# A change to a kernel

A Trainium2 kernel in Tile for eight cores. Each change is traced through the code before it is run; then its result is given, and at the end why.

## The inputs

From the reference program:

~~~python
kernel_name = 'mk_conv_attn_hybrid_d2_conv_nhwc96_61e016'
~~~

The reference program's inputs, by name, type and shape, before any split over the cores:

~~~text
x: bfloat16 [32, 56, 56, 96]
L0_conv_ln_w: bfloat16 [96]
L0_conv_ln_b: bfloat16 [96]
L0_conv_w_in: bfloat16 [96, 384]
L0_conv_b_in: bfloat16 [384]
L0_conv_conv_w: bfloat16 [3, 3, 192, 96]
L0_conv_conv_b: bfloat16 [96]
L1_attn_w1: bfloat16 [192, 96]
L1_attn_bn1_gamma: bfloat16 [192]
L1_attn_bn1_beta: bfloat16 [192]
L1_attn_bn1_mean: bfloat16 [192]
L1_attn_bn1_var: bfloat16 [192]
L1_attn_r: bfloat16 [192, 192]
L1_attn_i: bfloat16 [192, 192]
L1_attn_rb: bfloat16 [192]
L1_attn_ib: bfloat16 [192]
L1_attn_w2: bfloat16 [96, 192]
L1_attn_bn2_gamma: bfloat16 [96]
L1_attn_bn2_beta: bfloat16 [96]
L1_attn_bn2_mean: bfloat16 [96]
L1_attn_bn2_var: bfloat16 [96]
L1_ffn_W1: bfloat16 [384, 96]
L1_ffn_b1: bfloat16 [384]
L1_ffn_W2: bfloat16 [96, 384]
L1_ffn_b2: bfloat16 [96]
~~~

## The kernel

This version passes the check below. Parts that the changes do not touch are left out, as marked.

~~~python
import heapq
import random
from types import SimpleNamespace
import numpy as np
import ml_dtypes
from concourse import mybir
from concourse.libnrt import ArmIdentity
from concourse.kernels.custom_comms.operand import get_peer_info
F32 = mybir.dt.float32
F16 = mybir.dt.float16
BF = mybir.dt.bfloat16
U16 = mybir.dt.uint16
I32 = mybir.dt.int32
ACT = mybir.ActivationFunctionType
ALU = mybir.AluOpType
ET = mybir.EngineType
MAGIC = float(1.5 * 2**31)
P = 112
J = 28
C = 96
H = 192
NS = 28
EPS = 1e-5
def input_shard_spec():
    return {"x": (("core_a", "core_b", "hbm"), None, None, None)}
def _dft_tables():
    N = 3136
    bf = ml_dtypes.bfloat16
    y = np.arange(56)
    s = np.arange(28)
    c = np.cos(2 * np.pi * np.outer(y, s) / 56)
# ... lines 32 to 81 left out
NI = 4
T1W = 98
class _Buf:
    def __init__(self, tag, make):
        self.tag, self.make, self.users, self.tile, self.slot = tag, make, 0, None, None
    @property
    def t(self):
        if self.tile is None:
            self.tile = self.make()
        return self.tile
SAME, CROSS = 130.0, 200.0
BOOT = {"D": 3800.0, "P": 6000.0, "A": 2500.0}
class _Op:
    def __init__(self, engs, fn, deps, alloc, bufs, bias, dma, lag):
        self.engs, self.fn, self.deps, self.alloc, self.bufs = engs, fn, deps, alloc, bufs
        self.bias, self.dma, self.lag = bias, dma, lag
        self.start = self.eng = None
class _Sched:
    def __init__(self, caps):
        self.caps, self.ops, self.last, self.readers, self.bias = caps, [], {}, {}, 0
    def buf(self, tag, make):
        return _Buf(tag, make)
    def add(self, engs, fn, r=(), w=(), alloc=(), dma=None, lag=0):
        deps, bufs = set(), []
        me = len(self.ops)
        for k in r:
            if k in self.last:
                deps.add(self.last[k])
        for k in w:
            if k in self.last:
                deps.add(self.last[k])
            deps.update(self.readers.get(k, ()))
        for k in r:
            self.readers.setdefault(k, []).append(me)
        for k in w:
            self.last[k] = me
            self.readers[k] = []
        for k in {id(b): b for b in [(k[0] if isinstance(k, tuple) else k) for k in (*r, *w)] if isinstance(b, _Buf)}.values():
            bufs.append(k)
            k.users += 1
        deps.discard(me)
        self.ops.append(_Op(engs, fn, deps, alloc, bufs, self.bias, dma, lag))
    def run(self, weight, seed, sigma):
        self.weight = weight
        ops, n = self.ops, len(self.ops)
# ... lines 127 to 132 left out
        for i in range(n - 1, -1, -1):
            o = ops[i]
            c = min(c for _, c in o.engs) + o.lag + (2000 + sum(o.dma) if o.dma else 0)
            tail[i] = c + max((tail[s] for s in succ[i]), default=0.0)
        rng = random.Random(seed)
# ... lines 138 to 143 left out
        def ready(o, e):
            return max((done_at[d] + ops[d].lag + (SAME if ops[d].eng == e else CROSS) for d in o.deps), default=0.0)
        while started < n:
            virt, rest = {}, []
            for i in avail:
                o = ops[i]
                if any(len(slots[b.tag]) < sum(c.tag == b.tag for c in o.alloc) for b in o.alloc):
                    rest.append(i)
                    continue
                best = None
                for e, c in o.engs:
                    rt = ready(o, e)
                    at = max(virt.get(e, 0), free.get(e, 0), t, rt)
                    score = at + c + self.weight.get(e, 0.0) * c
                    if best is None or score < best[0]:
                        best = (score, e, c, at, rt)
                _, e, c, at, rt = best
                if o.dma and lanes[len(o.dma) - 1] > t:
                    at = rt = max(at, lanes[len(o.dma) - 1])
                if at > t:
                    if at == rt:
                        heapq.heappush(events, (at, -1, ""))
                    if max(free.get(e, 0), rt) <= t or rt <= max(virt.get(e, 0), free.get(e, 0), t):
                        virt[e] = at + c
                    rest.append(i)
# ... lines 169 to 171 left out
                free[e] = end = t + c
                if o.dma:
                    iss = t
                    for d in o.dma:
                        iss += c / len(o.dma)
                        dfree = max(dfree, iss + 650) + d
                        lanes.pop(0)
# ... lines 179 to 182 left out
                heapq.heappush(events, (free[e], -1, ""))
                heapq.heappush(events, (end + o.lag + SAME, i, ""))
                done_at[i] = end
            avail = rest
# ... lines 187 to 191 left out
            while events and events[0][0] <= t:
# ... lines 193 to 198 left out
                for s in succ[i]:
                    left[s] -= 1
                    if not left[s]:
                        avail.append(s)
                        fresh = True
                for b in ops[i].bufs:
                    b.users -= 1
                    if b.users == 0:
                        heapq.heappush(events, (t + CROSS - SAME, b.slot, b.tag))
            if fresh:
                avail.sort(key=lambda i: -prio[i])
        self.makespan = max(done_at)
        return sorted(range(n), key=lambda i: ops[i].start)
GROUPS = ((0, 16), (16, 12))
BANKS = tuple(range(0, J, 4))
SC = 7
PIECES = [[(0, 28)], [(0, 16), (16, 12)], [(0, 16), (16, 12)], [(0, 12), (12, 8), (20, 8)]]
CAPS = {
    "ps": 8, "xn4": 7, "tT": 3, "hb": 4, "zs": 2, "zl": 3, "zp": 3, "zx": 3, "gt": 10, "us": 2, "ul": 2,
    "yT": 4, "qT": 3, "hh": 3, "f1": 3,
}
VARIANTS = [(4064.31, 8861.0, 0, 1.5, 1, -0.43, 396676, 1000)]
def _act(n, ap=0):
    return 60 + n / 1.2 + 93 * ap
def _d1(n):
    return 75 + n / 0.96
def _d2(n):
    return 75 + n * 0.53
def _d4(n):
    return 75 + n * 0.265
def _pool(n):
    return 110 + n * 1.94
def _pe(cols):
    return 15 + cols * 0.515
SCALE = [("D", _d1(384)), ("P", _pool(384)), ("A", 920.0)]
NORM = [("D", 2 * _d1(384) + 130), ("P", 2 * _pool(384) + 100), ("A", 1280.0)]
EW = [("D", _d2(SC * H)), ("P", _pool(SC * H))]
def _plan(S, K, BIAS, BS, BB):
    def ps32():
        return S.buf("ps", lambda: K.psum(F32))
    def ps16():
        return S.buf("ps", lambda: K.psum(F16))
    def wk(tag, shape, dt, nm=None):
        return S.buf(tag, lambda: K.wk.tile(shape, dt, name=nm or tag, tag=nm or tag, bufs=CAPS[tag]))
    def ring(tag):
        b = S.buf(tag, None)
        b.make = lambda: K.rings[tag][b.slot]
        return b
    def evac(out, in_, n, r, w, relu=False, func=None):
        S.add(
            [("A", _act(n)), ("D", _d1(n) + 10)],
            lambda e: K.copy(e, out(), in_(), relu),
            r=r,
            w=w,
        )
    def stats_ops(i, src, key, tag):
        st, rs = K.small(f"st{tag}{i}", [P, J, 3]), K.small(f"rs{tag}{i}", [P, J])
        for b in BANKS:
            def bn(e, b=b):
                stv = st()[:].rearrange("p (a b) s -> p a (b s)", b=2)
                for a in range(b // 2, b // 2 + 2):
                    K.nc.vector.bn_stats(
                        out=stv[:, a, :], in_=src()[:, 2 * a : 2 * a + 2, 0:C].rearrange("p j c -> p c j")
                    )
            S.add([("D", 540)], bn, r=[(key, b)], w=[("st" + tag, i, b)])
        for g, (j0, n) in enumerate(GROUPS):
            S.add(
                [("D", 1560 + 210 * (tag == "c") + 120 * (tag == "b"))]
                + ([("P", 2800 + 500 * (tag == "c") + 200 * (tag == "b"))] if i or tag != "a" else []),
                lambda e, j0=j0, n=n: K.rsq(e, st(), rs(), j0, n, tag == "c", K.std(i) if tag == "b" else None),
                r=[("st" + tag, i, b) for b in range(j0, j0 + n, 4)],
                w=[("rs" + tag, i, g)],
            )
        return st, rs
    def bc(ap, n):
        return ap.unsqueeze(2).to_broadcast([P, n, C])
    def front(i):
        S.bias = (NI - 1 - i) * BIAS
        xt, hpk = (lambda: K.xt[i]), ("hp", i % 2)
        _, rs1 = stats_ops(i, xt, ("x", i), "a")
        for j0 in BANKS:
            g = 0 if j0 < 16 else 1
            pt, xn = ps16(), wk("xn4", [P, 4, C], F16)
            S.add(
                SCALE,
                lambda e, xn=xn, j0=j0: K.scale(e, xn.t[:], xt(), rs1(), j0, 4),
                r=[("rsa", i, g), (("x", i), j0)],
# ... lines 286 to 302 left out
        S.add(
            [("P", 260)],
            lambda e: K.nc.gpsimd.tensor_copy(K.hp[i % 2][0:C, 29, 2:114:2], K.hp[i % 2][0:C, 1, 3:115:2]),
            r=[(hpk, 0)],
            w=[(hpk, "r")],
        )
        S.add(
            [("P", 260)],
            lambda e: K.nc.gpsimd.tensor_copy(K.hp[i % 2][0:C, 0, 3:115:2], K.hp[i % 2][0:C, 28, 2:114:2]),
            r=[(hpk, 24)],
            w=[(hpk, "l")],
        )
        t1 = lambda: K.t1f(i)[:, :, 0:C]
        for j0 in BANKS:
# ... lines 317 to 334 left out
            S.add(
# ... lines 336 to 338 left out
                ),
                r=[pc] + (["w1T", "w2T", "ab", "fw1T", "fw2T", "fb"] if i > 1 else []),
                w=[(("t1", i), j0)],
            )
# ... lines 343 to 351 left out
        for g, (g0, n) in enumerate(GROUPS):
            zs = wk("zs", [P, 16, H], BF)
            for j0 in range(g0, g0 + n, 4):
                pt, tT, hb = ps16(), ring("tT"), wk("hb", [P, 4, H], BF)
                S.add(
                    [("E", _pe(4 * P))],
# ... lines 358 to 371 left out
                    def proj(e, ph=ph, tT=tT, k=k):
                        for q in range(2):
                            K.nc.tensor.matmul(
                                ph.t[0:P, q * H : (q + 1) * H],
                                lhsT=tT.t[:, (k + q) * P : (k + q + 1) * P],
                                rhs=K.w1T[:],
                                start=True,
                                stop=True,
                            )
# ... lines 381 to 407 left out
            S.add(
# ... lines 409 to 411 left out
                w=[("zd", i, g)],
                dma=[n * 60.0] * 4,
            )
    def spectral(i):
        S.bias = (NI - 1 - i) * BIAS + BS
        for s0 in range(0, NS, SC):
            zl, zp, zx, us = ring("zl"), ring("zp"), wk("zx", [P, SC, H], BF), wk("us", [P, SC, H], BF)
            S.add(
                [("S", 380)],
# ... lines 421 to 423 left out
                alloc=[zl, zx],
                dma=[870.0],
            )
            def load_x(e, zx=zx, s0=s0):
                for h in range(2):
                    K.nc.sync.dma_start(
                        out=zx.t[h * 56 : h * 56 + 56], in_=K.zrows[i][56 - h * 56 : P - h * 56, s0 : s0 + SC, :]
                    )
            S.add([("S", 760)], load_x, r=[("zd", i, 0), ("zd", i, 1), (zl, "slot")], w=[zx], dma=[435.0] * 2)
            def mul(e, t, a):
                K.eng(e).tensor_tensor(
                    out=t.t[0:P], in0=t.t[0:P], in1=K.ab[:, a : a + 1, :].to_broadcast([P, SC, H]), op=ALU.mult
                )
            S.add(EW, lambda e, zl=zl: mul(e, zl, 0), r=["ab"], w=[zl])
            S.add(EW, lambda e, zx=zx: mul(e, zx, 1), r=["ab"], w=[zx])
            o = int(s0 == 0)
            def comb(e, out, a, b, op, o=o):
                K.eng(e).tensor_tensor(out=out.t[0:P, o:], in0=a.t[0:P, o:], in1=b.t[0:P, o:], op=op)
            S.add(EW, lambda e, zl=zl, zx=zx, zp=zp, c=comb: c(e, zp, zl, zx, ALU.add), r=[zl, zx], w=[zp], alloc=[zp])
            S.add(EW, lambda e, zl=zl, zx=zx, c=comb: c(e, zl, zl, zx, ALU.subtract), r=[zx], w=[zl])
            for si in range(0, SC, 2):
                n = min(2, SC - si)
                gts = []
                for k in range(si, si + n):
                    pg, gt = ps32(), wk("gt", [P, 2, H], BF)
                    gts.append(gt)
                    def step2(e, pg=pg, zl=zl, zp=zp, zx=zx, k=k, s=s0 + k):
                        for g in range(2):
                            o = pg.t[0:P, g * H : (g + 1) * H]
                            z = zl if g or not s else zp
                            K.nc.tensor.matmul(o, lhsT=K.s2t[:, s, g, :], rhs=z.t[:, k, :], start=True, stop=s > 0)
                            if not s:
                                K.nc.tensor.matmul(o, lhsT=K.s2x[:, g, :], rhs=zx.t[:, k, :], start=False, stop=True)
# ... lines 457 to 472 left out
                def step3(e, pu=pu, gts=gts, s=s0 + si):
                    for k, gt in enumerate(gts):
                        for g in range(2):
                            K.nc.tensor.matmul(
                                pu.t[0:P, k * H : (k + 1) * H],
                                lhsT=K.s3t[:, s + k, g, :],
                                rhs=gt.t[:, g, :],
                                start=(g == 0),
                                stop=(g == 1),
                            )
# ... lines 483 to 490 left out
            S.add(
# ... lines 492 to 494 left out
                w=[("ud", i, s0)],
                dma=[870.0],
            )
    def back(i):
        S.bias = (NI - 1 - i) * BIAS + BB
        t1 = lambda: K.t1f(i)[:, :, 0:C]
        for g0, n in GROUPS:
            ul = wk("ul", [P, 16, H], BF)
            S.add(
                [("S", 1520)],
# ... lines 505 to 507 left out
                alloc=[ul],
                dma=[n * 60.0] * 4,
            )
            for j0 in range(g0, g0 + n, 4):
# ... lines 512 to 514 left out
                    def step4(e, py=py, ul=ul, o=j0 - g0, hf=hf):
                        for q in range(4):
                            K.nc.tensor.matmul(
                                py.t[0:C, q * P : (q + 1) * P],
                                lhsT=ul.t[:, o + q, hf * C : (hf + 1) * C],
                                rhs=K.d4[:],
                                start=True,
                                stop=True,
                            )
# ... lines 524 to 534 left out
                def outp(e, po=po, yT=yT):
                    for q in range(4):
                        for hf in range(2):
                            K.nc.tensor.matmul(
                                po.t[0:P, q * C : (q + 1) * C],
                                lhsT=yT.t[:, hf, q * P : (q + 1) * P],
                                rhs=K.w2T[:, hf, :],
                                start=(hf == 0),
                                stop=(hf == 1),
                            )
                S.add([("E", _pe(8 * P))], outp, r=[(yT, 0), (yT, 1), "w2T", ("ones", "yT")], w=[po], alloc=[po])
                S.add(
                    [("D", _d1(384))],
                    lambda e, po=po, j0=j0: K.nc.vector.tensor_tensor(
                        out=t1()[:, j0 : j0 + 4, :],
                        in0=t1()[:, j0 : j0 + 4, :],
# ... lines 551 to 557 left out
        for g, (g0, n) in enumerate(GROUPS):
            for j0 in range(g0, g0 + n, 4):
                un = wk("xn4", [P, 4, C], F16)
                S.add(
                    NORM,
# ... lines 563 to 566 left out
                )
                S.add([("D", _d4(384))], lambda e, un=un: K.qmul(un.t[:], un.t[:]), w=[un])
                pt, qT, hh = ps16(), ring("qT"), wk("hh", [128, 3, 4 * P], F16)
                S.add(
                    [("E", _pe(4 * P))],
# ... lines 572 to 577 left out
                for m in range(3):
                    ph = ps32()
                    S.add(
                        [("E", _pe(4 * P))],
                        lambda e, ph=ph, qT=qT, m=m: K.nc.tensor.matmul(
                            ph.t[:, 0 : 4 * P], lhsT=K.fw1T[:, m, :], rhs=qT.t[:], start=True, stop=True
                        ),
                        r=[qT, "fw1T", ("ones", "qT")],
                        w=[ph],
                        alloc=[ph],
                    )
                    evac(lambda hh=hh, m=m: hh.t[:, m, :], lambda ph=ph: ph.t[:, 0 : 4 * P], 4 * P, [ph], [(hh, m)])
                    S.add(
                        [("D", 260), ("P", 1750)],
                        lambda e, hh=hh, m=m: K.eng(e).tensor_scalar(
                            out=hh.t[:, m, :],
                            in0=hh.t[:, m, :],
                            scalar1=K.b1[:, m : m + 1],
                            scalar2=0.0,
                            op0=ALU.add,
# ... lines 598 to 601 left out
                    )
                S.add([("D", _d4(3 * 4 * P))], lambda e, hh=hh: K.qmul(hh.t[:], hh.t[:]), w=[(hh, m) for m in range(3)])
                pf, f1 = ps32(), wk("f1", [P, 4, C], F16)
                def ffn2(e, pf=pf, hh=hh):
                    for q in range(4):
                        for m in range(3):
                            K.nc.tensor.matmul(
                                pf.t[0:P, q * C : (q + 1) * C],
                                lhsT=hh.t[:, m, q * P : (q + 1) * P],
                                rhs=K.fw2T[:, m, :],
                                start=(m == 0),
                                stop=(m == 2),
                            )
                S.add([("E", _pe(12 * P))], ffn2, r=[(hh, m) for m in range(3)] + ["fw2T"], w=[pf], alloc=[pf, f1])
                evac(
                    lambda f1=f1: f1.t[:], lambda pf=pf: pf.t[0:P, 0:384].rearrange("p (j c) -> p j c", c=C), 384, [pf], [f1]
                )
                S.add(
                    [("D", _d2(384)), ("P", _pool(384))],
                    lambda e, f1=f1: K.eng(e).tensor_tensor(
                        out=f1.t[:], in0=f1.t[:], in1=K.b2[:].unsqueeze(1).to_broadcast([P, 4, C]), op=ALU.add
                    ),
                    r=["fb"],
                    w=[f1],
                )
                S.add(
                    [("D", _d2(384)), ("P", _pool(384))],
                    lambda e, f1=f1, j0=j0: K.eng(e).tensor_tensor(
                        out=K.xt[i][:, j0 : j0 + 4, :], in0=f1.t[:], in1=t1()[:, j0 : j0 + 4, :], op=ALU.add
                    ),
                    r=[f1, (("t1", i), j0)],
                    w=[(("x", i), j0)],
                )
        for k, (j0, n) in enumerate(PIECES[i]):
            part = [(("x", i), b) for b in range(j0, j0 + n, 4)]
            S.add([("P", 700)], lambda e, k=k: K.send(i, k), r=part, w=[("sent", i, k)], lag=2500 + n * 270.0)
            S.add([("S", 380)], lambda e, k=k: K.store(i, k), r=part, w=[("out", i, k)], dma=[150 + 88.0 * n])
            S.bias = -1e6 + NI - i
            for lo, hi in ((1, 3), (3, 5), (5, 7), (7, 8)) if n == J else ((1, 4), (4, 8)) if n > 12 else ((1, 8),):
                S.add(
                    [("S", 850.0)],
                    lambda e, k=k, lo=lo, hi=hi: K.collect(i, k, lo, hi),
                    r=[("sent", i, k)],
                    w=[("all", i, k)],
                    dma=[(100 + 65.0 * n) * (hi - lo)],
                )
            S.bias = (NI - 1 - i) * BIAS + BB
    def arrive(key, t):
        S.add([("L" + str(key), 1.0)], lambda e: None, w=[key], lag=t)
    def prep():
        nc, A = K.nc, K.pre
        S.bias = NI * BIAS
        V = None if nc is None else nc.vector
        for i in range(NI):
            for b in BANKS:
                arrive((("x", i), b), (3900, 7700, 14300, 18700)[i])
        for k, t in (
            ("ldc", 8600), ("lde", 9700), ("ldb", 14900), ("lda", 16700), ("ldf", 16700), ("ld1", 12000), ("ld2", 27400), ("ld3", 31600)
        ):
            arrive(k, t)
        S.add([("D", 1150), ("A", 1500)], lambda e: K.copy(e, A.cw16, A.cwb, False), r=["ldc"], w=["cw16"])
        pwt, pb = S.buf("ps", lambda: K.psum(BF)), ps32()
        def tr(e):
            for h in range(2):
                nc.tensor.transpose(pwt.t[0:C, h * C : (h + 1) * C], A.win[:, h * C : (h + 1) * C], A.idb[0:C, 0:C])
        S.add([("E", 250)], tr, r=["ldc"], w=[pwt], alloc=[pwt])
        def lnbm(e):
            for h in range(2):
                nc.tensor.matmul(
                    pb.t[0:C, h : h + 1], lhsT=A.win[:, h * C : (h + 1) * C], rhs=A.lnb, start=True, stop=True
                )
        S.add([("E", 250)], lnbm, r=["ldc"], w=[pb], alloc=[pb])
        def centre(e):
            V = nc.vector
            for h in range(2):
                V.tensor_tensor(out=A.wf[:, h, :], in0=pwt.t[0:C, h * C : (h + 1) * C], in1=A.lnw, op=ALU.mult)
            V.tensor_reduce(out=A.red, in_=A.wf, axis=mybir.AxisListType.X, op=ALU.add)
            V.tensor_scalar(out=A.red, in0=A.red, scalar1=1.0 / C, scalar2=None, op0=ALU.mult)
            for h in range(2):
                V.tensor_scalar(
                    out=A.w16[:, h, 0:C], in0=A.wf[:, h, :], scalar1=A.red[:, h, :], scalar2=None, op0=ALU.subtract
                )
                V.tensor_tensor(out=A.w16[:, h, C : C + 1], in0=pb.t[0:C, h : h + 1], in1=A.bin[:, h : h + 1], op=ALU.add)
# ... lines 685 to 687 left out
            def comp(e, pw=pw, ky=ky):
                for r in range(3):
                    for h in range(2):
                        nc.tensor.matmul(
                            pw.t[0 : C + 1, r * C : (r + 1) * C],
                            lhsT=A.w16[:, h, :],
                            rhs=A.cw16[:, h, ky * 3 + 2 - r, :],
                            start=(h == 0),
                            stop=(h == 1),
                        )
            S.add([("E", 500)], comp, r=["w16", "cw16"], w=[pw], alloc=[pw])
            S.add(
                [("D", 390), ("A", 320)],
                lambda e, pw=pw, ky=ky: K.copy(
                    e, K.wc[0 : C + 1, ky], pw.t[0 : C + 1, 0 : 3 * C].rearrange("p (r c) -> p r c", r=3), False
                ),
                r=[pw],
                w=[("wc", ky)],
            )
        S.add(
            [("D", 170)],
            lambda e: nc.vector.tensor_tensor(
                out=K.wc[C : C + 1, 1, 1, :], in0=K.wc[C : C + 1, 1, 1, :], in1=A.cb, op=ALU.add
            ),
            r=["lde"],
            w=[("wc", 1)],
        )
        def fold(e, pref, np_, nh):
            eng = K.eng(e)
            g, b, m, v, sc, sh, ve, t = (getattr(A, pref + k) for k in ("gamma", "beta", "mean", "var", "sc", "sh", "ve", "t"))
            eng.tensor_scalar(out=ve, in0=v, scalar1=EPS, scalar2=None, op0=ALU.add)
            K.rsqrt(eng, t, sc, ve, 2)
            eng.tensor_tensor(out=sc, in0=sc, in1=g, op=ALU.mult)
            eng.tensor_tensor(out=sh, in0=m, in1=sc, op=ALU.mult)
            eng.tensor_tensor(out=sh, in0=b, in1=sh, op=ALU.subtract)
        S.add([("D", 2500), ("P", 3600)], lambda e: fold(e, "bn1", C, 2), r=["ldb"], w=["bn1"])
        S.add([("D", 2500), ("P", 3600)], lambda e: fold(e, "bn2", C, 1), r=["ldb"], w=["bn2"])
        def w1op(e):
            V = nc.vector
            V.tensor_reduce(out=A.red1, in_=A.w1, axis=mybir.AxisListType.X, op=ALU.add)
            V.tensor_scalar(out=A.red1, in0=A.red1, scalar1=1.0 / C, scalar2=None, op0=ALU.mult)
            for h in range(2):
                V.tensor_scalar(
                    out=A.w1s[:, h, 0:C],
                    in0=A.w1[:, h, :],
                    scalar1=A.red1[:, h, :],
                    scalar2=A.bn1sc[:, h : h + 1],
                    op0=ALU.subtract,
                    op1=ALU.mult,
                )
                V.tensor_copy(A.w1s[:, h, C : C + 1], A.bn1sh[:, h : h + 1])
        S.add([("D", 1200)], w1op, r=["lda", "bn1"], w=["w1s"])
        def w2op(e):
            V = nc.vector
            V.tensor_scalar(out=A.w2s[:, :, 0:C], in0=A.w2, scalar1=A.bn2sc, scalar2=None, op0=ALU.mult)
            V.tensor_copy(A.w2s[:, 0, C : C + 1], A.bn2sh)
            V.memset(A.w2s[:, 1, C : C + 1], 0.0)
        S.add([("D", 500)], w2op, r=["lda", "bn2"], w=["w2s"])
        for src, dst, nm in (("w1s", "w1T", "w1T"), ("w2s", "w2T", "w2T")):
            pt = ps16()
            def trw(e, pt=pt, src=src):
                for h in range(2):
                    nc.tensor.transpose(pt.t[0 : C + 1, h * C : (h + 1) * C], getattr(A, src)[:, h, :], K.id16[0:C, 0:C])
            S.add([("E", 200)], trw, r=[src], w=[pt], alloc=[pt])
            evac(
# ... lines 753 to 772 left out
        S.bias = -50000.0
# ... lines 774 to 781 left out
        S.bias = NI * BIAS
        def quant(e, src, dst):
            nc.vector.tensor_copy(dst, src)
            K.qmul(dst, dst)
        def quantb(e):
            quant(e, A.fb1, A.fb1q)
            nc.vector.tensor_copy(K.b1[:], A.fb1q)
            quant(e, A.fb2, K.b2[:])
        S.add([("D", 500)], lambda e: quant(e, A.fw1, A.fw1q), r=["ldf"], w=["fw1q"])
        S.add([("D", 500)], lambda e: quant(e, A.fw2, A.fw2q), r=["ldf"], w=["fw2q"])
        S.add([("D", 800)], quantb, r=["ldf"], w=["fb"])
        p1, p2 = ps16(), ps16()
        def trf(e):
            for g in range(3):
                nc.tensor.transpose(p1.t[0:C, g * 128 : (g + 1) * 128], A.fw1q[:, g * C : (g + 1) * C], K.id16[:, :])
        def trg(e):
            for g in range(3):
                nc.tensor.transpose(
                    p2.t[:, g * C : (g + 1) * C], A.fw2q[:, g * 128 : (g + 1) * 128], K.id16[0:C, 0:C]
                )
        S.add([("E", 300)], trf, r=["fw1q"], w=[p1], alloc=[p1])
        S.add([("E", 300)], trg, r=["fw2q"], w=[p2], alloc=[p2])
        evac(lambda: K.fw1T[0:C].rearrange("p g c -> p (g c)"), lambda: p1.t[0:C, 0:384], 384, [p1], ["fw1T"])
        evac(lambda: K.fw2T[:].rearrange("p g c -> p (g c)"), lambda: p2.t[:, 0 : 3 * C], 3 * C, [p2], ["fw2T"])
    prep()
    for i in range(NI):
# ... lines 808 to 810 left out
def _best(K):
    best = None
    for bias, bs, bb, wd, wa, wp, seed, sigma in VARIANTS:
        S = _Sched(CAPS)
        _plan(S, K, bias, bs, bb)
        order = S.run({"D": wd, "A": wa, "P": wp}, seed, sigma)
        if best is None or S.makespan < best[0].makespan:
            best = S, order
    return best
def kernel(tc, ins, outs):
    nc = tc.nc
    out = outs[0]
    ins = {k: v[tuple(slice(None) for _ in v.shape)] for k, v in ins.items()}
    x = ins["x"]
    assert x.shape[0] == NI
    l2p = {ArmIdentity(k, n=128).logical: ArmIdentity(k, n=128).pa for k in range(128)}
    d1n, d4n, s2n, s2xn, s3n = _dft_tables()
    d1d = nc.inline_tensor(d1n, name="dft1")
    d4d = nc.inline_tensor(d4n, name="dft4")
    s2d = nc.inline_tensor(s2n, name="dft2")
    s2xd = nc.inline_tensor(s2xn, name="dft2x")
    s3d = nc.inline_tensor(s3n, name="dft3")
    idd = nc.inline_tensor(np.eye(128, dtype=np.float16), name="eye16")
    idbd = nc.inline_tensor(np.eye(128).astype(ml_dtypes.bfloat16), name="eyebf")
    gb = [
        [nc.dram_tensor(f"gather{i}_{k}", [8, P, n * C], BF) for k, (_, n) in enumerate(PIECES[i])] for i in range(NI)
    ]
    NP = sum(len(v) for v in PIECES)
    zd = [nc.dram_tensor(f"zd{p}", [4, J, NS, H], BF) for p in range(NI)]
    ud = [nc.dram_tensor(f"ud{p}", [4, J, NS, H], BF) for p in range(NI)]
    def qmul(out_, in_):
        nc.vector.tensor_scalar(
            out=out_.bitcast(U16), in0=in_.bitcast(U16), scalar1=MAGIC, scalar2=MAGIC, op0=ALU.add, op1=ALU.subtract
        )
    def rsqrt(eng, t, y, v, steps):
        eng.tensor_scalar(
            out=y.bitcast(I32), in0=v.bitcast(I32), scalar1=-0.5, scalar2=float(0x5F3759DF), op0=ALU.mult, op1=ALU.add
        )
        for _ in range(steps):
            eng.tensor_tensor(out=t, in0=y, in1=y, op=ALU.mult)
            if eng is nc.vector:
                eng.scalar_tensor_tensor(out=t, in0=t, scalar=-0.5, in1=v, op0=ALU.mult, op1=ALU.mult)
                eng.scalar_tensor_tensor(out=y, in0=t, scalar=1.5, in1=y, op0=ALU.add, op1=ALU.mult)
            else:
                eng.tensor_tensor(out=t, in0=t, in1=v, op=ALU.mult)
                eng.tensor_scalar(out=t, in0=t, scalar1=-0.5, scalar2=1.5, op0=ALU.mult, op1=ALU.add)
                eng.tensor_tensor(out=y, in0=t, in1=y, op=ALU.mult)
    with (
        tc.sbuf_pool(name="const", bufs=1) as cst,
        tc.sbuf_pool(name="work", bufs=2, reuse_waits="tile") as wk,
        tc.psum_pool(name="psm", bufs=8) as psm,
        tc.collective(
            replica_groups=[list(range(8))], shared_outs=[g[:] for gs in gb for g in gs], sems=NP
        ) as cc,
    ):
        A = SimpleNamespace()
        arenas, off = [], [J * T1W]
        def carve(name, shape, dt):
            size = int(np.prod(shape[1:])) * (2 if dt == F32 else 1)
            size += size % 2
            if off[0] + size > J * T1W:
                arenas.append(wk.tile([128, J * T1W], F16, name=f"arena{len(arenas)}", tag="t1", bufs=NI))
                off[0] = 0
            ap = arenas[-1][0 : shape[0], off[0] : off[0] + int(np.prod(shape[1:])) * (2 if dt == F32 else 1)]
            off[0] += size
            if dt != F16:
                ap = ap.bitcast(dt)
            if len(shape) == 3:
                ap = ap.rearrange("p (a b) -> p a b", a=shape[1])
            elif len(shape) == 4:
                ap = ap.rearrange("p (a b c) -> p a b c", a=shape[1], b=shape[2])
            setattr(A, name, ap)
            return ap
        def load(eng, name, src, shape):
            eng.dma_start(out=carve(name, shape, BF), in_=src)
        xt = [cst.tile([P, J, C], BF, name=f"x{i}") for i in range(NI)]
        def load_x(i):
            nc.sync.dma_start(out=xt[i][:], in_=x[i].rearrange("y (h j) c -> (y h) j c", h=2))
        def const(eng, name, src, shape, dt):
            t = cst.tile(shape, dt, name=name)
            eng.dma_start(out=t[:], in_=src)
            return t
        warm = cst.tile([1, 2 * P], BF, name="warm")
        A.ones = warm[:, 0:P]
        sign = cst.tile([1, P], BF, name="sign")
        A.sign = sign[:]
        nc.vector.memset(A.ones, 1.0)
        nc.vector.memset(A.sign[:, 0:56], -1.0)
        nc.vector.memset(A.sign[:, 56:P], 1.0)
        nc.scalar.activation(warm[:, P : 2 * P], A.ones, ACT.Silu)
        load_x(0)
        cwv = ins["L0_conv_conv_w"].rearrange("y x (h d) o -> h d (y x) o", h=2)
        carve("cwb", [C, 2, 9, C], BF)
        for h in range(2):
            nc.scalar.dma_start(out=A.cwb[:, h], in_=cwv[h])
        idb = const(nc.scalar, "idb", idbd[:], [128, 128], BF)
        A.idb = idb[:]
        load(nc.scalar, "win", ins["L0_conv_w_in"][:, 0:H], [C, H])
        load(nc.scalar, "lnw", ins["L0_conv_ln_w"].unsqueeze(0).to_broadcast([C, C]), [C, C])
        load(nc.scalar, "lnb", ins["L0_conv_ln_b"].unsqueeze(1), [C, 1])
        load(nc.scalar, "bin", ins["L0_conv_b_in"][0:H].rearrange("(h d) -> d h", h=2), [C, 2])
        cb = cst.tile([C + 1, C], BF, name="cb")
        nc.sync.dma_start(out=cb[C : C + 1, :], in_=ins["L0_conv_conv_b"].unsqueeze(0))
        A.cb = cb[C : C + 1, :]
        id16 = const(nc.sync, "id16", idd[:], [128, 128], F16)
        load_x(1)
        for pref, nh in (("bn1", 2), ("bn2", 1)):
            for k in ("gamma", "beta", "mean", "var"):
                load(nc.sync, pref + k, ins[f"L1_attn_{pref}_{k}"].rearrange("(h p) -> p h", p=C), [C, nh])
        load(nc.sync, "w1", ins["L1_attn_w1"].rearrange("(h p) c -> p h c", p=C), [C, 2, C])
        load(nc.sync, "w2", ins["L1_attn_w2"].rearrange("c (h d) -> c h d", h=2), [C, 2, C])
        carve("rows", [1, 2 * H], BF)
        for k, nm in enumerate(("L1_attn_r", "L1_attn_i")):
            nc.sync.dma_start(out=A.rows[:, k * H : (k + 1) * H], in_=ins[nm].flatten()[0 : H * H : H + 1].unsqueeze(0))
        d1 = const(nc.sync, "d1", d1d[:], [P, P], BF)
        load_x(2)
        load(nc.sync, "fw1", ins["L1_ffn_W1"].rearrange("(g p) c -> p g c", p=128), [128, 3, C])
        A.fw1 = A.fw1.rearrange("p g c -> p (g c)")
        load(nc.sync, "fw2", ins["L1_ffn_W2"][:, :], [C, 384])
        load(nc.sync, "fb1", ins["L1_ffn_b1"].rearrange("(g p) -> p g", p=128), [128, 3])
        load(nc.sync, "fb2", ins["L1_ffn_b2"].unsqueeze(0).to_broadcast([P, C]), [P, C])
        load_x(3)
        s2t = const(nc.sync, "s2t", s2d[:], [114, NS, 2, P], BF)
        s2x = const(nc.sync, "s2x", s2xd[:], [P, 2, P], BF)
        s3t = const(nc.sync, "s3t", s3d[:], [P, NS, 2, P], BF)
        d4 = const(nc.sync, "d4", d4d[:], [P, P], BF)
        for nm, shape, dt in (
            ("wf", [C, 2, C], F32), ("red", [C, 2, 1], F32), ("w16", [C, 2, C + 1], F16),
            ("bn1sc", [C, 2], F32), ("bn1sh", [C, 2], F32), ("bn1ve", [C, 2], F32), ("bn1t", [C, 2], F32),
            ("bn2sc", [C, 1], F32), ("bn2sh", [C, 1], F32), ("bn2ve", [C, 1], F32), ("bn2t", [C, 1], F32),
            ("red1", [C, 2, 1], F32), ("w1s", [C, 2, C + 1], F16), ("w2s", [C, 2, C + 1], F16),
        ):
            carve(nm, shape, dt)
        A.cw16, A.fw1q, A.fw2q, A.fb1q = (t.bitcast(F16) for t in (A.cwb, A.fw1, A.fw2, A.fb1))
        wc = cst.tile([128, 3, 3, C], F16, name="wc")
        w1T = cst.tile([128, H], F16, name="w1T")
        w2T = cst.tile([128, 2, C], F16, name="w2T")
        ab = cst.tile([P, 2, H], BF, name="ab")
        b1 = cst.tile([128, 3], F32, name="b1")
        b2 = cst.tile([P, C], F16, name="b2")
        fw1T = cst.tile([128, 3, 128], F16, name="fw1T")
        fw2T = cst.tile([128, 3, C], F16, name="fw2T")
        for t in (wc, w1T, w2T, fw1T):
            nc.gpsimd.memset(t[C:128], 0.0)
        hp = []
        for i in range(2):
            t = cst.tile([128, 30, 116], F16, name=f"hp{i}")
            eng = (nc.vector, nc.gpsimd)[i]
            eng.memset(t[:, :, 0:2], 0.0)
            eng.memset(t[:, :, 114:116], 0.0)
# ... lines 961 to 966 left out
        for k in range(CAPS["tT"]):
            t = cst.tile([128, 4 * P], F16, name=f"tT{k}")
            rings["tT"].append(t)
        for k in range(CAPS["qT"]):
            t = cst.tile([128, 4 * P], F16, name=f"qT{k}")
            rings["qT"].append(t)
        for k in range(CAPS["yT"]):
            t = cst.tile([128, 2, 4 * P], BF, name=f"yT{k}")
            rings["yT"].append(t)
        for tag, k in ((tag, k) for tag in ("zl", "zp") for k in range(CAPS[tag])):
            t = cst.tile([114, SC, H], BF, name=f"{tag}{k}")
            for row, nm in enumerate(("L1_attn_rb", "L1_attn_ib")):
                nc.sync.dma_start(
                    out=t[P + row : P + row + 1, :, :], in_=ins[nm].unsqueeze(0).unsqueeze(0).to_broadcast([1, SC, H])
                )
            rings[tag].append(t)
        K = SimpleNamespace(
            nc=nc, wk=wk, xt=xt, hp=hp, wc=wc, w1T=w1T, w2T=w2T, d1=d1, d4=d4, s2t=s2t, s2x=s2x, s3t=s3t, ab=ab,
            fw1T=fw1T, fw2T=fw2T, b1=b1, b2=b2, qmul=qmul, rsqrt=rsqrt, pre=A, id16=id16,
        )
        class _T1:
            made = {}
            def __getitem__(self, i):
                if i not in self.made:
                    self.made[i] = wk.tile([128, J * T1W], F16, name=f"t1_{i}", tag="t1", bufs=NI)
                return self.made[i][0:P].rearrange("p (j c) -> p j c", c=T1W)
        t1full = _T1()
        K.t1f = lambda i: t1full[i]
        K.std = lambda i: t1full[i][:, :, C]
        _T1.made = {}
        K.zrows = [z[:].rearrange("q n s f -> (q n) s f") for z in zd]
        K.urows = [u[:].rearrange("q j s f -> (q j) s f") for u in ud]
        K.psum = lambda dt: psm.tile([128, 512 if dt == F32 else 1024], dt, name="ps", tag="ps")
        made = {}
        def small(name, shape):
            def get():
                if name not in made:
                    made[name] = cst.tile(shape, F32, name=name)
                return made[name]
            return get
        def copy(e, out_, in_, relu):
            if e == "A":
                nc.scalar.activation(out_, in_, ACT.Relu if relu else ACT.Copy)
            elif relu:
                nc.vector.tensor_scalar(out=out_, in0=in_, scalar1=0.0, scalar2=None, op0=ALU.max)
            else:
                nc.vector.tensor_copy(out_, in_)
        def rsq(e, st, rs, j0, n, shift, std):
            eng = K.eng(e)
            y, mean = rs[:, j0 : j0 + n], st[:, j0 : j0 + n, 1]
            ve = wk.tile([P, 16], F32, name="lnve", tag="lnve", bufs=4)
            t = wk.tile([P, 16], F32, name="lnt", tag="lnt", bufs=4)
            eng.tensor_scalar(
                out=ve[:, 0:n], in0=st[:, j0 : j0 + n, 2], scalar1=1.0 / C, scalar2=EPS, op0=ALU.mult, op1=ALU.add
            )
            rsqrt(eng, t[:, 0:n], y, ve[:, 0:n], 2)
            if std is not None:
                eng.tensor_tensor(out=std[:, j0 : j0 + n], in0=ve[:, 0:n], in1=y, op=ALU.mult)
            if shift:
                off = st[:, j0 : j0 + n, 0]
                if e == "D":
                    eng.scalar_tensor_tensor(out=off, in0=mean, scalar=-1.0, in1=y, op0=ALU.mult, op1=ALU.mult)
                else:
                    eng.tensor_tensor(out=off, in0=mean, in1=y, op=ALU.mult)
                    eng.tensor_scalar(out=off, in0=off, scalar1=-1.0, scalar2=None, op0=ALU.mult)
        def scale(e, out_, src, rs, j0, n):
            if e == "A":
                for k in range(n):
                    nc.scalar.activation(out_[:, k, :], src[:, j0 + k, :], ACT.Copy, scale=rs[:, j0 + k : j0 + k + 1])
            else:
                r = rs[:, j0 : j0 + n].unsqueeze(2).to_broadcast([P, n, C])
                K.eng(e).tensor_tensor(out=out_, in0=src[:, j0 : j0 + n, :], in1=r, op=ALU.mult)
        def relu_scaled(e, out_, ps, rs, j):
            for q in range(2):
                src, r = ps[0:P, q * H : (q + 1) * H], rs[:, j + q : j + q + 1]
                if e == "A":
                    nc.scalar.activation(out_[:, q, :], src, ACT.Relu, scale=r)
                else:
                    nc.vector.tensor_scalar(out=out_[:, q, :], in0=src, scalar1=r, scalar2=0.0, op0=ALU.mult, op1=ALU.max)
        def norm(e, out_, src, st, rs, j0, n):
            if e == "A":
                for k in range(n):
                    j = j0 + k
                    nc.scalar.activation(
                        out_[:, k, :], src[:, j, :], ACT.Identity, bias=st[:, j, 0:1], scale=rs[:, j : j + 1]
                    )
            else:
                m, r = (v.unsqueeze(2).to_broadcast([P, n, C]) for v in (st[:, j0 : j0 + n, 1], rs[:, j0 : j0 + n]))
                K.eng(e).tensor_tensor(out=out_, in0=src[:, j0 : j0 + n, :], in1=m, op=ALU.subtract)
                K.eng(e).tensor_tensor(out=out_, in0=out_, in1=r, op=ALU.mult)
        def transposes(pt, src, j0, rows):
            for q in range(4):
                nc.tensor.transpose(pt[0:rows, q * P : (q + 1) * P], src[:, j0 + q, 0:rows], id16[0:P, 0:P])
        def store_z(i, zs, g0, n):
            for q in range(4):
                nc.sync.dma_start(
                    out=zd[i][q % 2 * 2 + q // 2, g0 : g0 + n, :, :].rearrange("n s f -> s n f"), in_=zs[q * NS : (q + 1) * NS, 0:n, :]
                )
        def load_u(i, ul, g0, n):
            for q in range(4):
                nc.sync.dma_start(
                    out=ul[q * NS : (q + 1) * NS, 0:n, :], in_=ud[i][q % 2 * 2 + q // 2, g0 : g0 + n, :, :].rearrange("j s f -> s j f")
                )
        def store(i, k):
            j0, n = PIECES[i][k]
            o = out[i].rearrange("y (h j) c -> (y h) j c", h=2)
            nc.sync.dma_start(out=o[:, j0 : j0 + n, :], in_=xt[i][:, j0 : j0 + n, :])
        base_slot = [sum(len(v) for v in PIECES[:i]) for i in range(NI)]
        def send(i, k):
            j0, n = PIECES[i][k]
            flat = xt[i][:, j0 : j0 + n, :].rearrange("p j c -> p (j c)")
            for arm in tc.SwitchCoreId([ET.Pool], n=128):
                rank = arm.logical % 8
                base = arm.logical - rank
                if rank:
                    root = l2p[base]
                    pi = get_peer_info(arm.pa, root)
                    cc.remote_dma(
                        gb[i][k][rank],
                        flat,
                        remote_sem=cc.sems[base_slot[i] + k],
                        pid=root.pnc,
                        routing_id=root.rid,
                        dma_engine_mask=pi.peer_dma_mask,
                    )
                elif i == 0 and k == 0:
                    cc.wait_entry_barrier(synchronizes=[])
        def collect(i, k, lo, hi):
            j0, n = PIECES[i][k]
            for arm in tc.SwitchCoreId([ET.Pool, ET.SP], n=128):
                rank = arm.logical % 8
                base = arm.logical - rank
                if rank == 0:
                    if lo == 1:
                        tot = sum(get_peer_info(l2p[base + r], arm.pa).peer_dma_mask.bit_count() for r in range(1, 8))
                        cc.wait_inc(cc.sems[base_slot[i] + k], tot, acquire=[gb[i][k][:]])
                    o = out[NI * lo + i : NI * (hi - 1) + i + 1 : NI].rearrange("r y (h j) c -> r (y h) (j c)", h=2)
                    nc.sync.dma_start(out=o[:, :, j0 * C : (j0 + n) * C], in_=gb[i][k][lo:hi])
        engines = {"A": nc.scalar, "D": nc.vector, "P": nc.gpsimd}
        K.eng = lambda e: engines[e]
        K.scale, K.norm, K.relu_scaled = scale, norm, relu_scaled
        K.rings, K.small, K.copy, K.rsq, K.transposes = rings, small, copy, rsq, transposes
        K.store_z, K.load_u, K.store, K.send, K.collect = store_z, load_u, store, send, collect
        S, order = _best(K)
        with tc.manual_schedule(engines={ET.PE, ET.Activation, ET.DVE, ET.Pool, ET.SP}):
# ... lines 1112 to 1114 left out
~~~

## The check

Each version is built for the chip and then run in the instruction-level simulator with its race detector on. The run must end, and the outputs must be finite and agree with the reference within bounds. A version can fail by a data race, a semaphore race, a deadlock, NaN or inf, wrong values, a read of memory that it has not written, or a refusal by the build. The simulator fills memory that was never written with NaN and refuses most reads of bytes that still belong to an earlier tile. Tile gives a tile its slot at its first write; tiles of one tag take their slots in the order in which the code first writes them, while other ready work may be reordered; a deadlock over slots is found when the kernel is built. The race detector takes semaphore waits and drains, with what follows from them, as order. Queue order serves between TensorE's matmuls and transposes, except in the row-tile case below; on another engine it does not order a compute instruction's write after an earlier compute instruction's read, whatever the distance. It also counts as data races, when nothing orders them, two engines on one PSUM bank and 32-partition quadrant, reads included; two matmuls from different row tiles of one tiling mode into one bank and quadrant; and two Pool instructions in which different Q7 cores both read or both write the same 16 partitions, the cores being counted from each operand's start partition. A wait on an engine's compute instruction covers its earlier compute instructions. Most reads of SBUF or PSUM bytes last written under another tensor's name are refused, padding included.

## Change 1, to the kernel above

~~~diff
--- before.py
+++ after.py
@@ -217,7 +217,7 @@
     "ps": 8, "xn4": 7, "tT": 3, "hb": 4, "zs": 2, "zl": 3, "zp": 3, "zx": 3, "gt": 10, "us": 2, "ul": 2,
     "yT": 4, "qT": 3, "hh": 3, "f1": 3,
 }
-VARIANTS = [(4064.31, 8861.0, 0, 1.5, 1, -0.43, 396676, 1000)]
+VARIANTS = [(3000.0, 0.0, 0.0, 1.0, 0.5, 0.0, 0, 0.0)]
 def _act(n, ap=0):
     return 60 + n / 1.2 + 93 * ap
 def _d1(n):
@@ -263,8 +263,7 @@
             S.add([("D", 540)], bn, r=[(key, b)], w=[("st" + tag, i, b)])
         for g, (j0, n) in enumerate(GROUPS):
             S.add(
-                [("D", 1560 + 210 * (tag == "c") + 120 * (tag == "b"))]
-                + ([("P", 2800 + 500 * (tag == "c") + 200 * (tag == "b"))] if i or tag != "a" else []),
+                [("P", 560 + 280 * (tag == "b") + 560 * (tag == "c"))],
                 lambda e, j0=j0, n=n: K.rsq(e, st(), rs(), j0, n, tag == "c", K.std(i) if tag == "b" else None),
                 r=[("st" + tag, i, b) for b in range(j0, j0 + n, 4)],
                 w=[("rs" + tag, i, g)],
@@ -634,7 +633,7 @@
                 )
         for k, (j0, n) in enumerate(PIECES[i]):
             part = [(("x", i), b) for b in range(j0, j0 + n, 4)]
-            S.add([("P", 700)], lambda e, k=k: K.send(i, k), r=part, w=[("sent", i, k)], lag=2500 + n * 270.0)
+            S.add([("P", 700)], lambda e, k=k: K.send(i, k), r=part, w=[("sent", i, k)], dma=[100.0 * n], lag=2000)
             S.add([("S", 380)], lambda e, k=k: K.store(i, k), r=part, w=[("out", i, k)], dma=[150 + 88.0 * n])
             S.bias = -1e6 + NI - i
             for lo, hi in ((1, 3), (3, 5), (5, 7), (7, 8)) if n == J else ((1, 4), (4, 8)) if n > 12 else ((1, 8),):
@@ -714,14 +713,14 @@
         )
         def fold(e, pref, np_, nh):
             eng = K.eng(e)
-            g, b, m, v, sc, sh, ve, t = (getattr(A, pref + k) for k in ("gamma", "beta", "mean", "var", "sc", "sh", "ve", "t"))
+            g, b, m, v, sc, sh, ve = (getattr(A, pref + k) for k in ("gamma", "beta", "mean", "var", "sc", "sh", "ve"))
             eng.tensor_scalar(out=ve, in0=v, scalar1=EPS, scalar2=None, op0=ALU.add)
-            K.rsqrt(eng, t, sc, ve, 2)
+            eng.tensor_scalar(out=sc, in0=ve, scalar1=-0.5, scalar2=None, op0=ALU.pow)
             eng.tensor_tensor(out=sc, in0=sc, in1=g, op=ALU.mult)
             eng.tensor_tensor(out=sh, in0=m, in1=sc, op=ALU.mult)
             eng.tensor_tensor(out=sh, in0=b, in1=sh, op=ALU.subtract)
-        S.add([("D", 2500), ("P", 3600)], lambda e: fold(e, "bn1", C, 2), r=["ldb"], w=["bn1"])
-        S.add([("D", 2500), ("P", 3600)], lambda e: fold(e, "bn2", C, 1), r=["ldb"], w=["bn2"])
+        S.add([("P", 1400)], lambda e: fold(e, "bn1", C, 2), r=["ldb"], w=["bn1"])
+        S.add([("P", 1400)], lambda e: fold(e, "bn2", C, 1), r=["ldb"], w=["bn2"])
         def w1op(e):
             V = nc.vector
             V.tensor_reduce(out=A.red1, in_=A.w1, axis=mybir.AxisListType.X, op=ALU.add)
@@ -842,19 +841,6 @@
         nc.vector.tensor_scalar(
             out=out_.bitcast(U16), in0=in_.bitcast(U16), scalar1=MAGIC, scalar2=MAGIC, op0=ALU.add, op1=ALU.subtract
         )
-    def rsqrt(eng, t, y, v, steps):
-        eng.tensor_scalar(
-            out=y.bitcast(I32), in0=v.bitcast(I32), scalar1=-0.5, scalar2=float(0x5F3759DF), op0=ALU.mult, op1=ALU.add
-        )
-        for _ in range(steps):
-            eng.tensor_tensor(out=t, in0=y, in1=y, op=ALU.mult)
-            if eng is nc.vector:
-                eng.scalar_tensor_tensor(out=t, in0=t, scalar=-0.5, in1=v, op0=ALU.mult, op1=ALU.mult)
-                eng.scalar_tensor_tensor(out=y, in0=t, scalar=1.5, in1=y, op0=ALU.add, op1=ALU.mult)
-            else:
-                eng.tensor_tensor(out=t, in0=t, in1=v, op=ALU.mult)
-                eng.tensor_scalar(out=t, in0=t, scalar1=-0.5, scalar2=1.5, op0=ALU.mult, op1=ALU.add)
-                eng.tensor_tensor(out=y, in0=t, in1=y, op=ALU.mult)
     with (
         tc.sbuf_pool(name="const", bufs=1) as cst,
         tc.sbuf_pool(name="work", bufs=2, reuse_waits="tile") as wk,
@@ -936,8 +922,8 @@
         d4 = const(nc.sync, "d4", d4d[:], [P, P], BF)
         for nm, shape, dt in (
             ("wf", [C, 2, C], F32), ("red", [C, 2, 1], F32), ("w16", [C, 2, C + 1], F16),
-            ("bn1sc", [C, 2], F32), ("bn1sh", [C, 2], F32), ("bn1ve", [C, 2], F32), ("bn1t", [C, 2], F32),
-            ("bn2sc", [C, 1], F32), ("bn2sh", [C, 1], F32), ("bn2ve", [C, 1], F32), ("bn2t", [C, 1], F32),
+            ("bn1sc", [C, 2], F32), ("bn1sh", [C, 2], F32), ("bn1ve", [C, 2], F32),
+            ("bn2sc", [C, 1], F32), ("bn2sh", [C, 1], F32), ("bn2ve", [C, 1], F32),
             ("red1", [C, 2, 1], F32), ("w1s", [C, 2, C + 1], F16), ("w2s", [C, 2, C + 1], F16),
         ):
             carve(nm, shape, dt)
@@ -982,7 +968,7 @@
             rings[tag].append(t)
         K = SimpleNamespace(
             nc=nc, wk=wk, xt=xt, hp=hp, wc=wc, w1T=w1T, w2T=w2T, d1=d1, d4=d4, s2t=s2t, s2x=s2x, s3t=s3t, ab=ab,
-            fw1T=fw1T, fw2T=fw2T, b1=b1, b2=b2, qmul=qmul, rsqrt=rsqrt, pre=A, id16=id16,
+            fw1T=fw1T, fw2T=fw2T, b1=b1, b2=b2, qmul=qmul, pre=A, id16=id16,
         )
         class _T1:
             made = {}
@@ -1015,20 +1001,16 @@
             eng = K.eng(e)
             y, mean = rs[:, j0 : j0 + n], st[:, j0 : j0 + n, 1]
             ve = wk.tile([P, 16], F32, name="lnve", tag="lnve", bufs=4)
-            t = wk.tile([P, 16], F32, name="lnt", tag="lnt", bufs=4)
             eng.tensor_scalar(
                 out=ve[:, 0:n], in0=st[:, j0 : j0 + n, 2], scalar1=1.0 / C, scalar2=EPS, op0=ALU.mult, op1=ALU.add
             )
-            rsqrt(eng, t[:, 0:n], y, ve[:, 0:n], 2)
+            eng.tensor_scalar(out=y, in0=ve[:, 0:n], scalar1=-0.5, scalar2=None, op0=ALU.pow)
             if std is not None:
                 eng.tensor_tensor(out=std[:, j0 : j0 + n], in0=ve[:, 0:n], in1=y, op=ALU.mult)
             if shift:
                 off = st[:, j0 : j0 + n, 0]
-                if e == "D":
-                    eng.scalar_tensor_tensor(out=off, in0=mean, scalar=-1.0, in1=y, op0=ALU.mult, op1=ALU.mult)
-                else:
-                    eng.tensor_tensor(out=off, in0=mean, in1=y, op=ALU.mult)
-                    eng.tensor_scalar(out=off, in0=off, scalar1=-1.0, scalar2=None, op0=ALU.mult)
+                eng.tensor_tensor(out=off, in0=mean, in1=y, op=ALU.mult)
+                eng.tensor_scalar(out=off, in0=off, scalar1=-1.0, scalar2=None, op0=ALU.mult)
         def scale(e, out_, src, rs, j0, n):
             if e == "A":
                 for k in range(n):
~~~

### Trace

1. The hunks in order:
 - `VARIANTS` gets new biases, engine weights, seed and sigma: a new op order, no memory.
 - The `rsq` op becomes `[("P", ...)]` only; it touches `st*`, `rs*`, the `lnve` tag and the `std` column of t1.
 - The `send` op gets `dma=[100.0 * n], lag=2000`: scheduler figures only.
 - `fold` drops `t`, uses `ALU.pow`, and runs on Pool only; it touches `bn1*`, `bn2*`.
 - `rsqrt` is removed, along with its entry in `K`.
 - `bn1t` and `bn2t` leave the carve list, so arena offsets shift.
 - `rsq` drops tile `lnt`, uses `pow`, and loses its DVE-only `shift` branch.

2. Names. Does anything still read `rsqrt`, `t` or `lnt`? The printed users were `fold`, `rsq` and the namespace entry; all three are edited. `fold` now fetches seven attributes: gamma, beta, mean and var come from `load`, and sc, sh and ve from the carve list. For both prefixes all exist. `I32` is left unused, which is harmless.

3. Arena arithmetic, in F16 elements of `J * T1W` = 2744. Arena 0: cwb 1728, win 1920, lnw 2016, lnb 2018, bin 2020, bn1 inputs 2028, bn2 inputs 2036, w1 2228, w2 2420. `rows` needs 384, giving 2804 > 2744, so arena 1 opens. Arena 1: rows 384, fw1 672, fw2 1056, fb1 1060, fb2 1156, wf 1540, red 1544, w16 1738, then bn1sc 1742, bn1sh 1746, bn1ve 1750, bn2sc 1752, bn2sh 1754, bn2ve 1756, red1 1760, w1s 1954, w2s 2148. The old end was 2154. Still two arenas, and each F32 view starts at an even F16 offset, hence on 4 bytes. The tiles do not overlap.

4. Is each carved value written before its read? `ve` is written from `v` plus EPS; `sc` from `ve` by pow; `sc` is then multiplied by `g`; `sh` is `m*sc`, then `b - sh`. `w1op` reads `bn1sc` and `bn1sh` with `r=["lda", "bn1"]`, and `w2op` waits on `"bn2"`. The producer is now Pool and the consumers DVE; Tile sees the accesses and adds the semaphores. Nothing reads the removed `t`.

5. Is `pow` legal on Pool? The operands are SBUF only: `bn*` in the arena, `st` and `rs` in `cst`, `lnve` in `wk`. No PSUM appears, so the Trainium skill's PSUM page, which bars GpSimd from PSUM, does not strike. The form, one tensor, one immediate and `scalar2=None`, is the `tensor_scalar` form `fold` already used with `ALU.add`. The Trainium skill does not say which ALU ops Pool's `tensor_scalar` accepts; this remains the open build question. Both ops are confined to Pool by the diff, so no DVE `pow` is emitted.

6. Values: is `ve**-0.5` the same quantity? `ve` is the third statistic divided by C plus 1e-5, positive when that statistic is a sum of squares. The old code approximated the inverse square root with a bit trick and two Newton steps. `pow` to -0.5 computes it directly. For tag "b", `std = ve*y`, the square root, as before. For tag "c", `off = mean*y`, then times -1.0: the old Pool branch line for line. The `norm` ACT path uses it as bias and gets `-mean*rs`. Numerically this is no worse, and positive inputs give no NaN.

7. Lane placement on Pool. First trip: i=0, tag "a", group (0,16), `y = rs[:, 0:16]`, `ve[:, 0:16]`, `mean` from `st[:, 0:16, 1]`. Last: i=3, tag "c", group (16,12), `ve[:, 0:12]`, `rs[:, 16:28]`. All operands start at partition 0 over P = 112, cores 0 to 6; `fold` covers 96 partitions from 0. Each core therefore rewrites only its own partitions, so do two Pool instructions touch the same partitions by different cores? `memset(t[C:128], 0.0)` on `wc`, `w1T`, `w2T`, `fw1T` starts at 96, so there core 0 writes partitions 96 to 111, which core 6 writes in `rsq`; that these ops touch none of those tiles does not matter. No core mismatch arises among the `rsq` and `fold` ops themselves; against the memset the cores differ, so that pair has to be ordered.

8. In-chain dependencies: pow reads `ve` just written, `std` reads `ve` and `y`. In tag "c" `off` overwrites statistic 0, while `norm` on DVE or Pool reads statistic 1. These are ordinary tile accesses under one name, so Tile tracks them; nothing used a manual wait that the removed Newton steps carried.

9. Tag `lnve`, bufs=4: can it run out? Trips 1 to 4 take slots 0 to 3. Trip 5 wants slot 0, whose last reader is trip 1's `pow` or `std` multiply, earlier in the same Pool stream. Trip 24 (4 images x 3 tags x 2 groups, provided each stage calls it once per image) meets the same situation. The wait points backwards, so it cannot close a cycle.

10. Tag `t1`, bufs=4: two arenas plus t1_0 and t1_1 fill it, and t1_2 must wait for an arena. Does the new order let t1_2 be written before the arena's last reader? The write carries `["w1T", "w2T", "ab", "fw1T", "fw2T", "fb"] if i > 1`, which chain back through w1s, w2s, bn1, bn2, fw1q and fw2q. Wherever the new priorities put image 2, those ops start earlier in the order. Conv-weight readers precede through `wc`, though the conv lines are left out.

11. Does the new order as such break anything? `run` returns ops sorted by start, and an op becomes available only when `left[s]` reaches 0; `done_at` of each dependency precedes it. Slots are taken only when `slots[b.tag]` has enough, and freed when `users` is 0. These rules do not depend on weights, seed or sigma. Sigma 0 enters in lines left out. The order therefore stays topological in dependencies and slots, and Tile adds semaphores for data.

12. `send` with `dma`: one element gives `lanes[0]` and the 650 term, all planner arithmetic. `K.send` still runs on Pool and first calls `wait_entry_barrier` on rank 0; `collect` still has `r=[("sent", i, k)]`. Does the collect's semaphore total change? `tot` comes from `peer_dma_mask`, untouched. The `lo == 1` collect waits; later pieces of the same k follow through `w=[("all", i, k)]`, a chained write key, so they stay after it.

13. Weighing. Space shrinks by the `lnt` slots. No new buffer, semaphore or engine pair lacks tracking. The riskiest new access is `pow` on Pool writing `rs` ahead of `scale`; it closes through `("rs" + tag, i, g)` and Tile's tracking. What remains is a build refusal of `pow` on Pool, or an unlucky slot order in the new plan; no printed line shows either. The forecast is a pass.

Verdict before the run: it passes the check (chance of passing: 86 in 100).

### Result

The version was refused by the build.

~~~text
AssertionError: tensor_scalar on nc.gpsimd: op0=pow and op1=bypass must each be one of bypass, add, subtract, mult, max, min, is_equal, is_gt, is_ge, is_le, is_lt, the Pool engine's TENSOR_SCALAR op set (neuron-cc: NCC_IXCG966 "Instruction engine check failed (Pool)"; a bit-vector op pair is a Vector-engine-only form there, NCC_IBIR766). not_equal and the bit-vector ops run on nc.vector.tensor_scalar; divide, pow, mod and abs_max on neither engine's tensor_scalar
~~~

## Trying a fix

The message refuses `op0=pow` with `op1=bypass` in `tensor_scalar` on `nc.gpsimd`: Pool's set lacks `pow`, and neither engine's `tensor_scalar` takes it. Step 5 left that question open. The change brought `pow` in at two places, `fold` (`out=sc, in0=ve`) and `rsq` (`out=y, in0=ve[:, 0:n]`), both on `P` only; the message does not say which was met first. Moving them to DVE would be refused too. A repair has to supply `ve**-0.5` from `mult` and `add` alone: the removed bit-pattern seed and two Newton steps, in their Pool form. These need scratch. In `fold`, `sh` serves, because it has `ve`'s shape and dtype and is first written after `sc` is final; `rsq` gets `lnt` back.

~~~diff
--- before.py
+++ after.py
@@ -716,5 +716,5 @@
             g, b, m, v, sc, sh, ve = (getattr(A, pref + k) for k in ("gamma", "beta", "mean", "var", "sc", "sh", "ve"))
             eng.tensor_scalar(out=ve, in0=v, scalar1=EPS, scalar2=None, op0=ALU.add)
-            eng.tensor_scalar(out=sc, in0=ve, scalar1=-0.5, scalar2=None, op0=ALU.pow)
+            K.rsqrt(eng, sh, sc, ve)
             eng.tensor_tensor(out=sc, in0=sc, in1=g, op=ALU.mult)
             eng.tensor_tensor(out=sh, in0=m, in1=sc, op=ALU.mult)
@@ -842,4 +842,13 @@
             out=out_.bitcast(U16), in0=in_.bitcast(U16), scalar1=MAGIC, scalar2=MAGIC, op0=ALU.add, op1=ALU.subtract
         )
+    def rsqrt(eng, t, y, v):
+        eng.tensor_scalar(
+            out=y.bitcast(I32), in0=v.bitcast(I32), scalar1=-0.5, scalar2=float(0x5F3759DF), op0=ALU.mult, op1=ALU.add
+        )
+        for _ in range(2):
+            eng.tensor_tensor(out=t, in0=y, in1=y, op=ALU.mult)
+            eng.tensor_tensor(out=t, in0=t, in1=v, op=ALU.mult)
+            eng.tensor_scalar(out=t, in0=t, scalar1=-0.5, scalar2=1.5, op0=ALU.mult, op1=ALU.add)
+            eng.tensor_tensor(out=y, in0=t, in1=y, op=ALU.mult)
     with (
         tc.sbuf_pool(name="const", bufs=1) as cst,
@@ -969,5 +978,5 @@
         K = SimpleNamespace(
             nc=nc, wk=wk, xt=xt, hp=hp, wc=wc, w1T=w1T, w2T=w2T, d1=d1, d4=d4, s2t=s2t, s2x=s2x, s3t=s3t, ab=ab,
-            fw1T=fw1T, fw2T=fw2T, b1=b1, b2=b2, qmul=qmul, pre=A, id16=id16,
+            fw1T=fw1T, fw2T=fw2T, b1=b1, b2=b2, qmul=qmul, rsqrt=rsqrt, pre=A, id16=id16,
         )
         class _T1:
@@ -1005,5 +1014,6 @@
                 out=ve[:, 0:n], in0=st[:, j0 : j0 + n, 2], scalar1=1.0 / C, scalar2=EPS, op0=ALU.mult, op1=ALU.add
             )
-            eng.tensor_scalar(out=y, in0=ve[:, 0:n], scalar1=-0.5, scalar2=None, op0=ALU.pow)
+            t = wk.tile([P, 16], F32, name="lnt", tag="lnt", bufs=4)
+            rsqrt(eng, t[:, 0:n], y, ve[:, 0:n])
             if std is not None:
                 eng.tensor_tensor(out=std[:, j0 : j0 + n], in0=ve[:, 0:n], in1=y, op=ALU.mult)
~~~

Both `pow` instructions are gone, and what replaces them is the Pool branch of the base kernel, built only from `mult` and `add`. `lnt` returns at its old size with 4 slots, so space stays within the passing version's; `sh` holds scratch only until `m*sc` overwrites it. The remaining risk is the new op order from `VARIANTS`, which the build never reached, with Pool figures that still count the shorter chain. Dependencies and slots keep that order legal, so a pass is likely. Chance of passing: 84 in 100.

The patched version passed the check.

The run confirms that the rest of the change, its new plan included, builds and passes once both `pow` forms are gone; the patched version was not run on a chip. The patch cures the fault but gives up the direct power and the saved `lnt` space. "From `mult` and `add` alone" is too strong: the message limits only `tensor_scalar`. That the build "never reached" the new order is also wrong: `_best(K)` computes the order before the ops are emitted, and the refusal came at the first `pow` emitted, so only the rest of that order was not reached. The planner's Pool figures, 560 and 1400, still need mending.

## Why change 1 failed

The deciding rule comes from the message: an ALU op is legal for an engine and an instruction together, and `tensor_scalar` with a power is legal on neither engine. Before the change, `rsqrt` protected both places: it reached the inverse square root through `tensor_scalar` and `tensor_tensor` instructions, and `scalar_tensor_tensor` on DVE, that used only multiply and add.

On a chip. The build refuses this version, so no program exists and nothing reaches a chip.

The trace in hindsight. Step 5 stood at the faulty lines and asked the right question, "is `pow` legal on Pool?". It then relied on the form that `fold` "already used with `ALU.add`". That matches the operands but not the op, and legality depends on the op. It left an "open build question", which step 13 weighed lightly because "no printed line shows either".

The printed code gave a warning without proving the refusal. The original `rsqrt` used only `mult` and `add`, and no printed instruction of the passing kernel used `pow`; the change introduced a new pairing of op, instruction and engine. The rule itself appears only in the message.

Step 6's numerical argument did not bear on the build. Step 3's arithmetic holds, and the patched version keeps it, since its scratch in `fold` is `sh` and `bn1t` and `bn2t` stay out of the carve list. The order that step 11 argued for passed with the patch.

To carry over. When a change brings an ALU op to an engine's `tensor_scalar` that the passing kernel never used there, check that op against the engine's op set for that instruction; the same operand form with `add` proves nothing about `pow`.
